# A change to a kernel

A Trainium2 kernel in Tile. Each change is traced through the code before it is run; then its result is given, and at the end why.

## The inputs

From the reference program:

~~~python
kernel_name = 'mk_macaron_d1_jaxref_r8_7cb82f'
~~~

The reference program's inputs, by name, type and shape:

~~~text
L0_attn_x: float32 [1, 2048, 128]
L0_attn_norm1_g: float32 [128]
L0_attn_norm1_b: float32 [128]
L0_attn_qkv_w: float32 [384, 128]
L0_attn_proj_w: float32 [128, 128]
L0_attn_proj_b: float32 [128]
L0_attn_norm2_g: float32 [128]
L0_attn_norm2_b: float32 [128]
L0_attn_fc1_w: float32 [512, 128]
L0_attn_fc1_b: float32 [512]
L0_attn_fc2_w: float32 [128, 512]
L0_attn_fc2_b: float32 [128]
L0_ffn_Wqkv: float32 [6, 128, 3072]
L0_ffn_q_scale: float32 [6, 64]
L0_ffn_k_scale: float32 [6, 64]
L0_ffn_Wo: float32 [6, 1024, 128]
L0_ffn_ln_g: float32 [6, 128]
L0_ffn_ln_b: float32 [6, 128]
L0_ffn_W1: float32 [6, 128, 682]
L0_ffn_b1: float32 [6, 682]
L0_ffn_W2: float32 [6, 341, 128]
L0_ffn_b2: float32 [6, 128]
~~~

## The kernel

This version passes the check below. Parts that the changes do not touch are left out, as marked.

~~~python
import math
from contextlib import ExitStack
import concourse.bass as bass
import concourse.tile as tile
from concourse import mybir
from concourse._compat import with_exitstack
F32 = mybir.dt.float32
BF16 = mybir.dt.bfloat16
AF = mybir.ActivationFunctionType
ALU = mybir.AluOpType
AX = mybir.AxisListType
PSUM = bass.MemoryType.PSUM
P = 128
N = 2048
DEPTH = 6
HEADS = 16
DH = 64
INNER = HEADS * DH
WIN = 32
CH = 512
NCH = N // CH
AC = 256
NAC = N // AC
SK = 2 * WIN
STEPS = 4
DI = 341
LASTI = DI - 2 * P
HID = 512
LN_EPS = 1e-5
POS = {
    "tabq": [(-10, 132)],
    "tabk": [(-9, 107)],
    "ss": [(-7, 133)],
    "vwin": [(-1, 143)],
    "gq0": [(-5, 12)],
    "gq1": [(-4, 2)],
    "e0": [(0, 65)],
    "e1": [(0, 66)],
    "nrm": [(1, 8)],
    "qn": [(-2, 94)],
    "ek": [(-1, 88)],
    "proj": [(-9, 127), (-8, 30), (-8, 32), (-8, 34), (-8, 35), (-8, 72)],
    "vproj": [(-2, 63), (-2, 95)],
    "norms": [(-4, 36), (-4, 55), (-4, 60)],
    "rk": [(-4, 180), (-3, 30)],
    "sk0": [(-2, 20)],
    "sk1": [(-1, 128)],
    "te": [(2, 42), (2, 43)],
    "av": [(2, 126), (2, 166), (2, 167)],
    "out": [(4, 96), (4, 98)],
    "sim": [(0, 47), (0, 48), (0, 49)],
    "ff": [(11, 78), (11, 83), (12, 124), (13, 46), (13, 112), (14, 26), (15, 121), (15, 145),
        (16, 10), (17, 118), (17, 160), (17, 172), (19, 14), (19, 40), (19, 41), (22, 101),
        (22, 162)],
    "ff2": [(11, 140), (12, 3), (13, 91), (14, 46), (14, 113), (14, 161), (15, 77), (16, 86),
        (16, 123), (16, 147), (16, 171), (16, 174), (17, 11), (17, 28), (17, 74), (17, 100),
        (17, 120)],
    "ff3": [(10, 163), (10, 164), (10, 165), (10, 170), (10, 172), (10, 176), (11, 27), (11, 93),
        (11, 102), (11, 122), (11, 125), (11, 136), (11, 138), (11, 141), (11, 147), (11, 152),
        (11, 177)],
    "start0": [(-14, 79), (-14, 105), (-13, 80), (-13, 106), (-11, 99), (-11, 173)],
    "start1": [(-10, 59), (-9, 168), (-8, 70), (-7, 6), (-7, 104), (-6, 169)],
    "start2": [(-7, 33), (-6, 13), (-6, 103), (-6, 114), (-5, 37), (-5, 44)],
    "start3": [(-5, 22), (-5, 45), (-4, 29), (-4, 64), (-3, 5), (-3, 87)],
    "sums0": [(-9, 108), (-9, 117), (-8, 71), (-8, 134), (-7, 67), (-7, 92), (-6, 23), (-6, 115)],
    "sums1": [(-1, 131), (-1, 138), (0, 51), (0, 138), (1, 73), (1, 76), (2, 129), (2, 164)],
    "sums2": [(2, 167), (2, 175), (2, 178), (2, 179), (3, 58), (3, 135), (3, 137), (4, 139)],
    "sums3": [(4, 18), (4, 24), (4, 38), (4, 68), (4, 69), (4, 82), (4, 97), (4, 157)],
    "kv": [(5, 1)],
    "outs0": [(5, 4), (5, 7), (5, 15), (5, 19), (5, 20), (6, 9), (6, 39), (6, 54), (6, 110),
        (6, 154), (6, 159), (7, 15), (7, 17), (8, 16)],
    "outs1": [(5, 8), (10, 31), (11, 85), (12, 109), (12, 142), (12, 146), (12, 153), (13, 90),
        (14, 52), (14, 111), (14, 130), (14, 151), (14, 155), (14, 156)],
    "outs2": [(5, 21), (13, 53), (13, 144), (14, 50), (14, 89), (14, 119), (14, 149), (14, 153),
        (15, 84), (15, 148), (15, 150), (16, 146), (16, 151), (16, 153)],
    "outs3": [(5, 25), (15, 81), (16, 144), (16, 146), (16, 149), (16, 151), (16, 153), (17, 75),
        (17, 75), (17, 144), (17, 147), (17, 148), (17, 158), (18, 148)],
}
EXP_LN = "natural_log_exp_and_others"
LEAD = 8
GAP = 20
@with_exitstack
def kernel_body(ctx: ExitStack, tc: tile.TileContext, a: dict, out: bass.AP):
    nc = tc.nc
    const = ctx.enter_context(tc.tile_pool(name="const", bufs=1))
    work = ctx.enter_context(tc.tile_pool(name="work", bufs=2))
    dram = ctx.enter_context(tc.tile_pool(name="dram", bufs=2, space=bass.MemoryType.DRAM))
    ps_sim = ctx.enter_context(tc.tile_pool(name="ps_sim", bufs=2, space=PSUM))
    ps_small = ctx.enter_context(tc.tile_pool(name="ps_small", bufs=5, space=PSUM))
    ps_ss = ctx.enter_context(tc.tile_pool(name="ps_ss", bufs=1, space=PSUM))
    def small(name):
        return ps_small.tile([P, CH], F32, tag="small", name=name)
    def keep(shape, name, dtype=F32, src=None):
        t = const.tile(shape, dtype, name=name)
        if src is not None:
            dims = "abc"[: len(shape) - 1]
            flat = t.rearrange(f"p {' '.join(dims)} -> p ({' '.join(dims)})") if len(dims) > 1 else t
            if dtype == F32:
                nc.sync.dma_start(flat, src)
            else:
                nc.sync.dma_start(t, src)
        return t
    def load_qk(l, g):
        w = const.tile([P, 4, P], F32, tag=f"wqk{g}", name=f"wqk{g}_{l}")
        nc.sync.dma_start(
            w,
            a["Wqk"][l % DEPTH].rearrange("p (g f) -> p g f", g=4)[:, g, :]
            .rearrange("p (u f) -> p u f", u=4),
        )
        return w
    def load_v(l, j):
        w = const.tile([P, CH], F32, tag=f"wv{j}", name=f"wv{j}_{l}")
        nc.sync.dma_start(w, a["Wv"][l % DEPTH, :, j * CH : (j + 1) * CH])
        return w
    def load_o(l):
        w = const.tile([P, 8, P], F32, tag="wo", name=f"wo_{l}")
        nc.sync.dma_start(w, a["Wo"][l % DEPTH].rearrange("(c p) f -> p c f", p=P))
        return w
    def load_ffn(l):
        w1 = const.tile([P, 2, DI], F32, tag="w1", name=f"w1_{l}")
        w2 = const.tile([P, 3, P], F32, tag="w2", name=f"w2_{l}")
        l %= DEPTH
        nc.sync.dma_start(w1, a["W1"][l].rearrange("p (s f) -> p s f", s=2))
        nc.sync.dma_start(
            w2[:, 0:2, :], a["W2"][l, 0 : 2 * P, :].rearrange("(c p) f -> p c f", p=P)
        )
        nc.sync.dma_start(w2[0:LASTI, 2, :], a["W2"][l, 2 * P : DI, :])
        return w1, w2
    xo = const.tile([P, N], F32, name="xo")
    def load_x(f):
        nc.sync.dma_start(xo[:, f * CH : (f + 1) * CH], a["xT"][:, f * CH : (f + 1) * CH])
    load_x(0)
    sq_consts = keep([P, 3, P], "sq_consts", src=a["squares"].rearrange("p a b -> p (a b)"))
    ident, hmask, rot_m = (sq_consts[:, i, :] for i in range(3))
    wqk = [load_qk(0, g) for g in range(4)]
    rot = keep([P, 2, 2, AC], "rot", src=a["rot"])
    qks = keep([P, DEPTH, 2, 2], "qks", src=a["qks"])
    sel = keep([P, 3, 32], "sel", src=a["sel"].rearrange("p a b -> p (a b)"))
    band = keep([P, 2, SK], "band", BF16, a["band"])
    ident_b = keep([P, WIN], "ident_b", BF16, a["ident_b"])
    for f in range(1, NCH):
        load_x(f)
    wv = [load_v(0, j) for j in range(2)]
    wo = load_o(0)
    lvec = keep([P, DEPTH, 9], "lvec", src=a["lvec"].rearrange("p a b -> p (a b)"))
    wf = load_ffn(0)
    avec = keep([P, 10], "avec", src=a["avec"])
    wlin = const.tile([P, 3 * P + P + 2 * HID], F32, name="wlin")
    wqkv, wproj = wlin[:, 0 : 3 * P], wlin[:, 3 * P : 4 * P]
    wf1 = wlin[:, 4 * P : 4 * P + HID]
    wf2 = wlin[:, 4 * P + HID :].rearrange("p (c f) -> p c f", c=HID // P)
    for dst, src in (
        (wqkv, a["qkv_wT"]), (wproj, a["proj_wT"]), (wf1, a["fc1_wT"]),
        (wf2, a["fc2_wT"].rearrange("(c p) f -> p c f", p=P)),
    ):
        nc.sync.dma_start(dst, src)
    mean_w = const.tile([P, P], F32, name="mean_w")
    nc.vector.memset(mean_w, 1.0 / P)
    eps = const.tile([P, 4], F32, name="eps")
    for i, val in enumerate((LN_EPS, 1e-6, LN_EPS**2, math.log(0.5))):
        nc.vector.memset(eps[:, i : i + 1], val)
    xa = const.tile([P, N + 1], F32, name="xa")
    xf = const.tile([P, N + 1], F32, name="xf")
    def no_earlier(t):
        nc.gpsimd.memset(t[64:P, 0:1], 0.0)
    no_earlier(xa)
    no_earlier(xf)
    def halves(t0, n):
        return ((slice(0, 64), slice(t0, t0 + n)), (slice(64, P), slice(t0 + 1, t0 + n + 1)))
    def tokens(f):
        return slice(f * CH, (f + 1) * CH)
    def norm(src, nm, put, first=None):
        xc = work.tile([P, CH], F32, tag="xc", name=f"xc_{nm}", bufs=3)
        mean_ps = small(f"mean_{nm}")
        nc.tensor.matmul(mean_ps, mean_w, src, start=True, stop=True)
        yield
        nc.vector.tensor_tensor(xc, mean_ps, src, ALU.subtract)
        sq = work.tile([P, CH], F32, tag="lnsq", name=f"lnsq_{nm}", bufs=2)
# ... lines 179 to 188 left out
        for i, (dst, scale, bias, add) in enumerate(kinds):
            y = work.tile([P, CH], F32, tag="lny", name=f"lny{i}_{nm}", bufs=1)
            t = work.tile([P, CH], F32, tag="lnsq", name=f"lnt{i}_{nm}", bufs=2)
# ... lines 192 to 203 left out
    def times(dst, x, t):
        nc.vector.scalar_tensor_tensor(dst, t, -3.0, x, ALU.add, ALU.mult)
    def outer(m, f):
        def put(xc, t):
            for rows, cols in halves(f * CH, CH):
                times(xa[rows, cols], xc[rows], t[rows])
        yield from norm(xo[:, tokens(f)], f"o{m}_{f}", put)
    tabs = {}
    def tables(l, s):
        t = work.tile([P, 4, AC], F32, tag="tab", name=f"tab{s}_{l}", bufs=3)
        for i, (r, half, sign) in enumerate(((0, 0, 1.0), (1, 0, 1.0), (1, 1, -1.0), (0, 1, 1.0))):
            nc.gpsimd.tensor_scalar(
                t[:, i, :], rot[:, s, r, :], qks[:, l % DEPTH, s, half : half + 1], sign,
                ALU.mult, ALU.mult,
            )
        tabs[l, s] = t
    chunks = {}
    def chunk(l, c):
        return chunks.setdefault((l, c), {"nm": f"{l}_{c}"})
    def project(l, c, g):
        d = chunk(l, c)
        nm = f"{d['nm']}_{g}"
        if g % 2 == 0:
            for qk, bufs in (("q", 2), ("k", 3)):
                d[qk, g // 2] = work.tile(
                    [P, 2, 2, AC], F32, tag=f"ab{qk}", name=f"ab{qk}_{nm}", bufs=bufs
                )
        xs = xa[:, c * AC : (c + 1) * AC]
        both = []
        for s in range(2):
            ps = small(f"p{s}_{nm}")
            both.append(ps.rearrange("p (u t) -> p u t", u=2))
            for u in range(2):
                nc.tensor.matmul(
                    both[s][:, u, :], wqk[g][:, 2 * s + u, :], xs, start=True, stop=True
                )
        if c == NAC - 1 and l + 1 < 2 * DEPTH:
            wqk[g] = load_qk(l + 1, g)
        yield
        def rotate(s):
            prod = work.tile([P, 2, 2, AC], F32, tag="prod", name=f"prod{s}_{nm}", bufs=2)
            nc.vector.tensor_tensor(
                prod,
                both[s].unsqueeze(2).to_broadcast([P, 2, 2, AC]),
                tabs[l, s].rearrange("p (u v) t -> p u v t", u=2),
                ALU.mult,
            )
            nc.gpsimd.tensor_tensor(
                d["qk"[s], g // 2][:, :, g % 2, :], prod[:, 0], prod[:, 1], ALU.add
            )
        def square(s):
            sq = work.tile([P, 2, AC], F32, tag="sq", name=f"sq{s}_{nm}", bufs=4)
            nc.scalar.activation(sq, both[s], AF.Square)
            d["sq", g, s] = sq[:, 0, :]
            return sq
        rotate(0)
        yield
# ... lines 261 to 268 left out
    def square_sums(l, c, g2):
        d = chunk(l, c)
        if g2 == 0:
            d["ss"] = ps_ss.tile([P, 2, AC], F32, tag="ss", name=f"ss_{d['nm']}")
        for u in range(4):
            nc.tensor.matmul(
                d["ss"][32 * u : 32 * u + 32, 0, :], sel[:, g2, :],
                d["sq", 2 * g2 + u % 2, u // 2],
                start=(g2 == 0), stop=(g2 == 1),
            )
    def values_proj(l, c, i):
# ... lines 280 to 282 left out
        nm = f"{d['nm']}_{i}"
        if j == 0:
            d["v", t] = work.tile([P, INNER], F32, tag="v", name=f"v_{nm}", bufs=3)
        v = d["v", t]
        ps = small(f"pv_{nm}")
# ... lines 288 to 292 left out
    def values_windows(l, c, t):
        d = chunk(l, c)
        ti = 2 * c + t
        nm = f"{d['nm']}_{t}"
        v = d["v", t]
        w = work.tile([P, 3, CH], F32, tag="vw", name=f"vw_{nm}", bufs=2)
        vp = None if ti == 0 else d["v", 0] if t else chunks[l, c - 1]["v", 1]
        for u in range(2):
# ... lines 301 to 303 left out
            else:
                nc.sync.dma_start(w[r : r + 32, 0, :], vp[96:P, cols])
            nc.sync.dma_start(w[r + 32 : r + 64, 0, :], v[0:32, cols])
            nc.sync.dma_start(w[r : r + 64, 1, :], v[32:96, cols])
            nc.sync.dma_start(w[r : r + 64, 2, :], v[64 - r : P - r, cols])
        d["vs", t] = [
            [w[0:64, 0], v[0:64, 0:CH], w[0:64, 1], w[0:64, 2]],
            [w[64:P, 0], w[64:P, 2], w[64:P, 1], v[64:P, CH:]],
        ]
    def gather(l, c, qk, g2):
        d = chunk(l, c)
        off = 0 if qk == "q" else WIN
        if g2 == 0:
            d["h" + qk] = work.tile(
                [P, 8, off + AC], F32, tag=f"h{qk}", name=f"h{qk}_{d['nm']}"
            )
        for j in range(2):
            src = d[qk, g2][64 * j : 64 * j + 64]
            first = 4 * g2 + 2 * j
            if qk == "q":
                nc.sync.dma_start(
                    d["hq"][:, first : first + 2, :].rearrange("p i t -> p (i t)"),
                    src.rearrange("p u i t -> p u (i t)"),
                )
            else:
                for i in range(2):
                    nc.sync.dma_start(d["hk"][:, first + i, WIN:], src[:, :, i, :])
    def norms(l, c):
        d = chunk(l, c)
        ss = d["ss"]
        nc.vector.tensor_scalar(ss[:, 0, :], ss[:, 0, :], 2.0**18 * 1e-24, None, ALU.max)
        yield
        nc.scalar.activation(ss[:, 1, :], ss[:, 0, :], AF.Ln)
        nc.scalar.activation(ss[:, 1, :], ss[:, 1, :], AF.Exp, scale=-0.5)
        rn = work.tile([P, AC], F32, tag="rn", name=f"rn_{d['nm']}", bufs=1)
        nc.scalar.activation(rn, ss[:, 1, :], AF.Square)
        yield
        nc.vector.scalar_tensor_tensor(rn, rn, -0.5, ss[:, 0, :], ALU.mult, ALU.mult)
        nc.vector.scalar_tensor_tensor(rn, rn, 1.5, ss[:, 1, :], ALU.add, ALU.mult)
        d["rn"] = rn
    def query_norms(l, c):
        d = chunk(l, c)
        nt = small(f"nt_{d['nm']}")
        for t in range(2):
            nc.tensor.matmul(
                nt[:, HEADS * t : HEADS * t + HEADS],
                d["rn"][:, t * P : (t + 1) * P], sel[:, 2, 0:HEADS],
                start=True, stop=True,
            )
        rq = work.tile([P, 2, HEADS], F32, tag="rq", name=f"rq_{d['nm']}", bufs=2)
        nc.vector.tensor_copy(rq.rearrange("p t h -> p (t h)"), nt[:, 0 : 2 * HEADS])
        d["rq"] = rq
    def spread_norms(l, c):
        d = chunk(l, c)
        out = dram.tile([2, 2, 4, AC], F32, tag="rk", name=f"rkd_{d['nm']}")
        for i in range(2):
            row = 64 + 32 * i
            nc.sync.dma_start(out[:, i], d["rn"][row : row + 8, :])
        yield
        r = work.tile([P, 4, AC], F32, tag="rk", name=f"rk_{d['nm']}", bufs=1)
        src = out.rearrange("a b j t -> j (a b) t")
        for j in range(4):
            nc.sync.dma_start(
                r[32 * j : 32 * j + 32], src[j : j + 1].to_broadcast([32, 4, AC])
            )
        d["rk"] = r
    def scale_keys(l, c, g2):
        d = chunk(l, c)
        k = d["k", g2].rearrange("p u i t -> p u (i t)")
        r = d["rk"][:, 2 * g2 : 2 * g2 + 2, :].rearrange("p i t -> p (i t)")
        nc.vector.tensor_tensor(k, k, r.unsqueeze(1).to_broadcast([P, 2, CH]), ALU.mult)
        gather(l, c, "k", g2)
    def earlier_keys(l, c):
        d = chunk(l, c)
        first = d["hk"][:, :, 0:WIN]
        if c == 0:
            nc.gpsimd.memset(first, 0.0)
            return
        ps = small(f"pk_{d['nm']}")
        ps3 = ps[:, 0 : 8 * WIN].rearrange("p (h t) -> p h t", h=8)
        nc.tensor.matmul(ps3, rot_m, chunks[l, c - 1]["hk"][:, :, AC:], start=True, stop=True)
        nc.scalar.copy(first, ps3)
    def similarities(l, c, step):
        d = chunk(l, c)
        t, h8 = divmod(step, 2)
        nm = f"{d['nm']}_{step}"
        sims = [ps_sim.tile([P, CH], F32, tag="sim", name=f"sim_{nm}_{p}") for p in range(2)]
        peaks = [s[:, 4 * SK : 4 * SK + 4] for s in sims]
        sims = [s[:, 0 : 4 * SK].rearrange("p (i k) -> p i k", k=SK) for s in sims]
        masks = [(0, b) for b in range(4)] + [(1, 0)] * (2 * c + t == 0)
        for m, b in masks:
            for par in range(2):
                rows = slice(64 * par, 64 * par + 64)
                nc.tensor.matmul(
                    sims[par][WIN * b : WIN * b + WIN], ident_b[rows, :],
                    band[rows, m, :].unsqueeze(1).to_broadcast([64, 4, SK]),
                    start=(m == 0), stop=False, skip_group_check=True,
                )
        for i in range(4):
            for b in range(4):
                for par in range(2):
                    rows = slice(64 * par, 64 * par + 64)
                    at = t * P + WIN * b
                    nc.tensor.matmul(
                        sims[par][WIN * b : WIN * b + WIN, i, :],
                        d["hq"][rows, 4 * h8 + i, at : at + WIN],
                        d["hk"][rows, 4 * h8 + i, at : at + SK],
                        start=False, stop=True, skip_group_check=True,
                    )
        d["sims", step] = sims
        st8 = work.tile([P, 2, 4, 2], F32, tag="st8", name=f"st8_{nm}", bufs=3)
        d["st8", step] = st8
        rq = d["rq"][:, t, 8 * h8 : 8 * h8 + 8].rearrange("p (i r) -> p i r", r=2)
        for par in range(2):
            yield
            nc.vector.tensor_reduce(peaks[par], sims[par], AX.X, ALU.max, negate=True)
            nc.vector.tensor_tensor(st8[:, 0, :, par], peaks[par], rq[:, :, par], ALU.mult)
    def exponentials(l, c, step, par):
        d = chunk(l, c)
        t, h8 = divmod(step, 2)
        if par == 0:
            d["e", step] = work.tile(
                [P, 4, 2, SK], F32, tag="e", name=f"e_{d['nm']}_{step}", bufs=3
            )
        e, st8 = d["e", step], d["st8", step]
        rq = d["rq"][:, t, 8 * h8 : 8 * h8 + 8].rearrange("p (i r) -> p i r", r=2)
        for i in range(4):
            nc.scalar.activation(
                e[:, i, par, :], d["sims", step][par][:, i, :], AF.Exp,
                bias=st8[:, 0, i, par : par + 1],
                scale=rq[:, i, par : par + 1],
                accum_out=st8[:, 1, i, par : par + 1],
            )
    def normalised(l, c, step):
        d = chunk(l, c)
        st8 = d["st8", step]
        nc.vector.reciprocal(st8[:, 1], st8[:, 1])
        ef = d["e", step].rearrange("p i r k -> p (i r) k")
        nc.gpsimd.tensor_tensor(
            ef, ef,
            st8[:, 1].rearrange("p i r -> p (i r)").unsqueeze(2).to_broadcast([P, 8, SK]),
            ALU.mult,
        )
    def transposed(l, c, step):
        d = chunk(l, c)
        nm = f"{d['nm']}_{step}"
        te = small(f"te_{nm}")
# ... lines 451 to 456 left out
        eT = work.tile([P, 4, P], F32, tag="eT", name=f"eT_{nm}")
        d["eT", step] = eT
        nc.vector.tensor_copy(eT, te3)
    def values(l, c, step):
        d = chunk(l, c)
        t, h8 = divmod(step, 2)
        nm = f"{d['nm']}_{step}"
        if h8 == 0:
            d["oT", t] = work.tile([P, 2, 2, 2, P], F32, tag="oT", name=f"oT_{nm}", bufs=2)
        av = [
            small(f"av{u}_{nm}")[:, 0 : 2 * P].rearrange("p (m q) -> p m q", q=P)
            for u in range(2)
        ]
# ... lines 470 to 501 left out
    def feed_forward(layer, f):
        nonlocal wf
        l = layer % DEPTH
        nm = f"{layer}_{f}"
        t0 = f * CH
        x = None
        def put(xc, t):
            nonlocal x
            x = xc
            times(x, x, t)
            nc.gpsimd.tensor_scalar(
                x, x, lvec[:, l, 0:1], lvec[:, l, 1:2], ALU.mult, ALU.add
            )
        yield from norm(xf[:, tokens(f)], nm, put)
        yield
        w1, w2 = wf
        h = work.tile([P, 3, CH], F32, tag="h", name=f"h_{nm}", bufs=1)
        for j in range(3):
            r = P if j < 2 else LASTI
            ps = [small(f"pf_{nm}_{j}_{s}") for s in range(2)]
            for s in (1, 0):
                nc.tensor.matmul(
                    ps[s][:r], w1[:, s, j * P : j * P + r], x, start=True, stop=True
                )
            yield
            nc.scalar.preload_act_table_set("gelu_and_others")
            gate = work.tile([P, CH], F32, tag="gate", name=f"gate_{nm}_{j}", bufs=1)
            nc.scalar.activation(
                gate[:r], ps[1][:r], AF.Gelu, bias=lvec[:r, l, 6 + j : 7 + j]
            )
            nc.scalar.preload_act_table_set(EXP_LN)
            yield
            nc.vector.scalar_tensor_tensor(
                h[:r, j, :], ps[0][:r], lvec[:r, l, 3 + j : 4 + j], gate[:r],
                ALU.add, ALU.mult,
            )
            yield
        y = small(f"yf_{nm}")
        for j in range(3):
            r = P if j < 2 else LASTI
            nc.tensor.matmul(y, w2[:r, j, :], h[:r, j, :], start=(j == 0), stop=(j == 2))
        if f == NCH - 1 and layer + 1 < 2 * DEPTH:
            wf = load_ffn(layer + 1)
        yield
        final = l + 1 == DEPTH
        if final:
            x = work.tile([P, CH], F32, tag="gate", name=f"last_{nm}", bufs=1)
        for rows, cols in halves(t0, CH):
            nc.vector.scalar_tensor_tensor(
                x[rows] if final else xa[rows, cols],
                y[rows], lvec[rows, l, 2:3], xf[rows, cols], ALU.add, ALU.add,
            )
        if final:
            at = tokens(f)
            nc.vector.scalar_tensor_tensor(xo[:, at], x, 0.5, xo[:, at], ALU.mult, ALU.add)
            if layer + 1 == 2 * DEPTH:
                nc.sync.dma_start(out[:, at], xo[:, at])
    lin = {}
    def elu1(dst, src, lo):
        nc.vector.tensor_scalar(lo, src, 0.0, None, ALU.min)
        nc.scalar.activation(lo, lo, AF.Exp)
        nc.vector.scalar_tensor_tensor(dst, src, 0.0, lo, ALU.max, ALU.add)
    def scaled(first, at):
        def put(xc, t):
            lin[at] = xc
            times(xc, xc, t)
            nc.gpsimd.tensor_scalar(
                xc, xc, avec[:, first : first + 1], avec[:, first + 1 : first + 2],
                ALU.mult, ALU.add,
            )
        return put
    def linear_sums(f):
        then = scaled(0, ("hn", f))
        once = xf[:, tokens(f)]
        def put(xc, t2, t):
            times(once, once, t)
            then(xc, t2)
        yield from norm(xo[:, tokens(f)], f"ol_{f}", put, first=once)
        yield
        hn = lin["hn", f]
        ps = small(f"plq_{f}")
        nc.tensor.matmul(ps, wqkv[:, 0:P], hn, start=True, stop=True)
        lo = work.tile([P, CH], F32, tag="gate", name=f"lo_{f}", bufs=1)
        elu1(xa[:, f * CH + 1 : (f + 1) * CH + 1], ps, lo)
        yield
        if f == 0:
            lin["kv"] = ps_ss.tile([P, 2, AC], F32, tag="ss", name="kv_ps")
        kv_ps = lin["kv"].rearrange("p a t -> p (a t)")
        kvs = []
        for i in range(2):
            ps = small(f"plkv_{f}_{i}").rearrange("p (j u d) -> p j u d", j=2, u=2)
            for j in range(2):
                blk = 2 * i + j
# ... lines 595 to 597 left out
            kv = work.tile([P, 2, CH], F32, tag="prod", name=f"lkv_{f}_{i}", bufs=2)
# ... lines 599 to 612 left out
    def linear_kv():
        kv_ps = lin["kv"].rearrange("p a t -> p (a t)")
        t = work.tile([P, 2, P], F32, tag="rn", name="wl_kv", bufs=1)
        kv, km = t[:, 0], t[:, 1]
        nc.vector.scalar_tensor_tensor(kv, kv_ps[:, 0:P], -1.0, hmask, ALU.mult, ALU.mult)
        ksum = work.tile([P, 1], F32, tag="rstd", name="wl_ksum", bufs=2)
        nc.vector.tensor_copy(ksum, kv_ps[:, P : P + 1])
        nc.vector.tensor_scalar(km, hmask, ksum, None, ALU.mult)
        lin["w"] = kv, km
    def linear_out(f):
        kv, km = lin["w"]
        q, x = xa[:, f * CH + 1 : (f + 1) * CH + 1], xf[:, tokens(f)]
        den, num = small(f"pld_{f}"), small(f"pln_{f}")
        nc.tensor.matmul(den, km, q, start=True, stop=True)
        nc.tensor.matmul(num, kv, q, start=True, stop=True)
        y = work.tile([P, CH], F32, tag="lnsq", name=f"ly_{f}", bufs=2)
        nc.scalar.activation(y, den, AF.Ln, bias=eps[:, 1:2])
        nc.scalar.activation(y, y, AF.Exp, scale=-1.0)
        nc.vector.scalar_tensor_tensor(den, den, 1e-6, y, ALU.add, ALU.mult)
        nc.vector.scalar_tensor_tensor(y, den, -2.0, y, ALU.add, ALU.mult)
        z = work.tile([P, CH], F32, tag="gate", name=f"lz_{f}", bufs=1)
        nc.vector.tensor_tensor(z, num, y, ALU.mult)
        yp = small(f"ply_{f}")
        nc.tensor.matmul(yp, wproj, z, start=True, stop=True)
        nc.vector.scalar_tensor_tensor(x, yp, avec[:, 2:3], x, ALU.add, ALU.add)
        nc.gpsimd.tensor_tensor(xo[:, tokens(f)], xo[:, tokens(f)], x, ALU.add)
        yield
        yield from norm(x, f"l2_{f}", scaled(3, ("hn2", f)))
# ... lines 641 to 643 left out
        hs = [
            work.tile([P, 2, CH], F32, tag="prod", name=f"lh_{f}_{i}", bufs=2) for i in range(2)
# ... lines 646 to 666 left out
    def at(step, pos, fn, *args):
        plan.setdefault(step, []).append((pos, len(plan.get(step, ())), fn, args))
    def more(gen):
        next(gen, None)
    def pieces(gen, t0, places):
        for step, pos in places:
            at(t0 + step, pos, more, gen)
    per = STEPS * NAC
    for l in range(2 * DEPTH):
        base = per * l + (GAP if l >= DEPTH else 0)
        def put(key, t0, fn, *args):
            places = POS[key]
            if len(places) > 1:
                pieces(fn(*args), t0, places)
            else:
                at(t0 + places[0][0], places[0][1], fn, *args)
        put("tabq", base, tables, l, 0)
        put("tabk", base, tables, l, 1)
        for c in range(NAC):
# ... lines 686 to 689 left out
            for g2 in range(2):
                put("ss", t0 + 2 * g2, square_sums, l, c, g2)
                put("gq" + "01"[g2], t0, gather, l, c, "q", g2)
                put("sk" + "01"[g2], t0, scale_keys, l, c, g2)
            for t in range(2):
                put("vwin", t0 + 2 * t, values_windows, l, c, t)
                put("out", t0 + 2 * t, output, l, c, t)
            put("norms", t0, norms, l, c)
            put("rk", t0, spread_norms, l, c)
            put("qn", t0, query_norms, l, c)
            put("ek", t0, earlier_keys, l, c)
            for s in range(STEPS):
                put("sim", t0 + s, similarities, l, c, s)
                put("e0", t0 + s, exponentials, l, c, s, 0)
                put("e1", t0 + s, exponentials, l, c, s, 1)
                put("nrm", t0 + s, normalised, l, c, s)
                put("te", t0 + s, transposed, l, c, s)
                put("av", t0 + s, values, l, c, s)
        for f in range(NCH):
            key = "ff"
            if l % DEPTH == DEPTH - 1 and f >= 2:
                key = f"ff{f}"
# ... lines 712 to 723 left out
def _shape_constants():
    import ml_dtypes
    import numpy as np
    freqs = np.arange(0, DH, 2, dtype=np.float64)
    inv = 1.0 / 10000.0 ** (freqs / DH)
    base = (freqs + 0.4 * DH) / (1.4 * DH)
    t = np.arange(AC, dtype=np.float64)[None, :]
    ang = inv[:, None] * t
    scale = base[:, None] ** ((t - AC // 2) / (WIN // 2))
    cos, sin = np.cos(ang), np.sin(ang)
    rot = np.stack(
        [
            np.stack([8.0 * cos * scale, 8.0 * sin * scale], 1),
            np.stack([cos / scale, sin / scale], 1),
        ],
        1,
    )
    rot *= 2.0**9
    rot = np.tile(rot.reshape(32, -1), (4, 1)).astype(np.float32)
    back = base ** (AC / (WIN // 2))
    c, s = np.diag(back * np.cos(AC * inv)), np.diag(back * np.sin(AC * inv))
    one = np.block([[c, -s], [s, c]]).reshape(2, 32, 2, 32).transpose(1, 0, 3, 2).reshape(64, 64)
    rot_m = np.kron(np.eye(2), one)
    i, j = np.arange(WIN)[:, None], np.arange(SK)[None, :]
    near = (j >= i) & (j <= i + WIN)
    off = np.stack([~near, near & (j < WIN)], 1)
    band = np.zeros((2, 2 * WIN, 2, SK), np.float32)
    band[:, :WIN] = np.where(off, -(2.0**100), 0.0)
    band = band.reshape(P, 2, SK).astype(ml_dtypes.bfloat16)
    ident_b = np.tile(np.eye(2 * WIN, WIN), (2, 1)).astype(ml_dtypes.bfloat16)
    r = np.arange(P)
    squares = np.stack(
        [r[:, None] == r[None, :], r[:, None] // 8 == r[None, :] // 8, rot_m], 1
    ).astype(np.float32)
    sel = np.zeros((P, 3, 32), np.float32)
    for i in range(2):
        sel[r, i, 4 * i + r // 32] = 2.0**18
    for h in range(HEADS):
        sel[32 * (h // 2 % 2) + 4 * (h // 8) + 2 * (h // 4 % 2) + h % 2, 2, h] = 1.0
    return {
        "rot": rot,
        "band": band,
        "ident_b": ident_b,
        "squares": squares,
        "sel": sel,
    }
def _laid_out(i):
    import numpy as np
    g = {k: np.asarray(v) for k, v in i.items()}
    a = _shape_constants()
    a["xT"] = g["L0_attn_x"][0].T
    w = g["L0_ffn_Wqkv"]
    qk = w[:, :, : 2 * INNER].reshape(DEPTH, P, 2, 2, 2, 2, 2, 2, 32)
# ... lines 777 to 783 left out
    qks = np.stack([g["L0_ffn_q_scale"], g["L0_ffn_k_scale"]], 1).reshape(DEPTH, 2, 2, 32)
    a["qks"] = np.tile(qks.transpose(3, 0, 1, 2).reshape(32, -1), (4, 1))
# ... lines 786 to 791 left out
    lvec = [g["L0_ffn_ln_g"][:, None], g["L0_ffn_ln_b"][:, None], g["L0_ffn_b2"][:, None], b1]
# ... lines 793 to 799 left out
def kernel(**inputs):
# ... lines 801 to 805 left out
    for name, v in _laid_out(inputs).items():
        arrays[f"in_{name}"] = v
        aps[name] = nc.dram_tensor(
            f"in_{name}", v.shape, mybir.dt.from_np(v.dtype), kind="ExternalInput"
        ).ap()
    out = nc.dram_tensor("out_xT", (P, N), F32, kind="ExternalOutput").ap()
# ... lines 812 to 816 left out
~~~

## The check

Each version is built for the chip and then run in the instruction-level simulator with its race detector on. The run must end, and the outputs must be finite and agree with the reference within bounds. A version can fail by a data race, a semaphore race, a deadlock, NaN or inf, wrong values, a read of memory that it has not written, or a refusal by the build. The simulator fills memory that was never written with NaN and refuses most reads of bytes that still belong to an earlier tile. Tile gives a tile its slot at its first write; tiles of one tag take their slots in the order in which the code first writes them, while other ready work may be reordered; a deadlock over slots is found when the kernel is built. The race detector takes semaphore waits and drains, with what follows from them, as order. Queue order serves between TensorE's matmuls and transposes, except in the row-tile case below; on another engine it does not order a compute instruction's write after an earlier compute instruction's read, whatever the distance. It also counts as data races, when nothing orders them, two engines on one PSUM bank and 32-partition quadrant, reads included; two matmuls from different row tiles of one tiling mode into one bank and quadrant; and two Pool instructions in which different Q7 cores both read or both write the same 16 partitions, the cores being counted from each operand's start partition. A wait on an engine's compute instruction covers its earlier compute instructions. Most reads of SBUF or PSUM bytes last written under another tensor's name are refused, padding included.

## Change 1, to the kernel above

~~~diff
--- before.py
+++ after.py
@@ -28,8 +28,8 @@
 HID = 512
 LN_EPS = 1e-5
 POS = {
-    "tabq": [(-10, 132)],
-    "tabk": [(-9, 107)],
+    "tabq": [(-11, 150), (-10, 165)],
+    "tabk": [(-9, 30), (-9, 150)],
     "ss": [(-7, 133)],
     "vwin": [(-1, 143)],
     "gq0": [(-5, 12)],
@@ -38,7 +38,6 @@
     "e1": [(0, 66)],
     "nrm": [(1, 8)],
     "qn": [(-2, 94)],
-    "ek": [(-1, 88)],
     "proj": [(-9, 127), (-8, 30), (-8, 32), (-8, 34), (-8, 35), (-8, 72)],
     "vproj": [(-2, 63), (-2, 95)],
     "norms": [(-4, 36), (-4, 55), (-4, 60)],
@@ -130,12 +129,12 @@
     def load_x(f):
         nc.sync.dma_start(xo[:, f * CH : (f + 1) * CH], a["xT"][:, f * CH : (f + 1) * CH])
     load_x(0)
-    sq_consts = keep([P, 3, P], "sq_consts", src=a["squares"].rearrange("p a b -> p (a b)"))
-    ident, hmask, rot_m = (sq_consts[:, i, :] for i in range(3))
+    sq_consts = keep([P, 2, P], "sq_consts", src=a["squares"].rearrange("p a b -> p (a b)"))
+    ident, hmask = (sq_consts[:, i, :] for i in range(2))
     wqk = [load_qk(0, g) for g in range(4)]
-    rot = keep([P, 2, 2, AC], "rot", src=a["rot"])
     qks = keep([P, DEPTH, 2, 2], "qks", src=a["qks"])
-    sel = keep([P, 3, 32], "sel", src=a["sel"].rearrange("p a b -> p (a b)"))
+    sel = keep([P, 2, 32], "sel", src=a["sel"].rearrange("p a b -> p (a b)"))
+    turn = keep([P, 3], "turn", src=a["turn"])
     band = keep([P, 2, SK], "band", BF16, a["band"])
     ident_b = keep([P, WIN], "ident_b", BF16, a["ident_b"])
     for f in range(1, NCH):
@@ -211,9 +210,11 @@
     tabs = {}
     def tables(l, s):
         t = work.tile([P, 4, AC], F32, tag="tab", name=f"tab{s}_{l}", bufs=3)
-        for i, (r, half, sign) in enumerate(((0, 0, 1.0), (1, 0, 1.0), (1, 1, -1.0), (0, 1, 1.0))):
+        nc.sync.dma_start(t, a["rot"][s].rearrange("p (i t) -> p i t", i=4))
+        yield
+        for i, (half, sign) in enumerate(((0, 1.0), (0, 1.0), (1, -1.0), (1, 1.0))):
             nc.gpsimd.tensor_scalar(
-                t[:, i, :], rot[:, s, r, :], qks[:, l % DEPTH, s, half : half + 1], sign,
+                t[:, i, :], t[:, i, :], qks[:, l % DEPTH, s, half : half + 1], sign,
                 ALU.mult, ALU.mult,
             )
         tabs[l, s] = t
@@ -224,9 +225,10 @@
         d = chunk(l, c)
         nm = f"{d['nm']}_{g}"
         if g % 2 == 0:
-            for qk, bufs in (("q", 2), ("k", 3)):
+            for qk, bufs in (("q", 2), ("k", 4)):
+                width = AC + WIN * (qk == "k")
                 d[qk, g // 2] = work.tile(
-                    [P, 2, 2, AC], F32, tag=f"ab{qk}", name=f"ab{qk}_{nm}", bufs=bufs
+                    [P, 2, 2, width], F32, tag=f"ab{qk}", name=f"ab{qk}_{nm}", bufs=bufs
                 )
         xs = xa[:, c * AC : (c + 1) * AC]
         both = []
@@ -249,7 +251,7 @@
                 ALU.mult,
             )
             nc.gpsimd.tensor_tensor(
-                d["qk"[s], g // 2][:, :, g % 2, :], prod[:, 0], prod[:, 1], ALU.add
+                d["qk"[s], g // 2][:, :, g % 2, WIN * s :], prod[:, 0], prod[:, 1], ALU.add
             )
         def square(s):
             sq = work.tile([P, 2, AC], F32, tag="sq", name=f"sq{s}_{nm}", bufs=4)
@@ -312,11 +314,9 @@
         ]
     def gather(l, c, qk, g2):
         d = chunk(l, c)
-        off = 0 if qk == "q" else WIN
         if g2 == 0:
-            d["h" + qk] = work.tile(
-                [P, 8, off + AC], F32, tag=f"h{qk}", name=f"h{qk}_{d['nm']}"
-            )
+            width = AC + WIN * (qk == "k")
+            d["h" + qk] = work.tile([P, 8, width], F32, tag=f"h{qk}", name=f"h{qk}_{d['nm']}")
         for j in range(2):
             src = d[qk, g2][64 * j : 64 * j + 64]
             first = 4 * g2 + 2 * j
@@ -327,7 +327,7 @@
                 )
             else:
                 for i in range(2):
-                    nc.sync.dma_start(d["hk"][:, first + i, WIN:], src[:, :, i, :])
+                    nc.sync.dma_start(d["hk"][:, first + i, :], src[:, :, i, :])
     def norms(l, c):
         d = chunk(l, c)
         ss = d["ss"]
@@ -343,16 +343,14 @@
         d["rn"] = rn
     def query_norms(l, c):
         d = chunk(l, c)
-        nt = small(f"nt_{d['nm']}")
+        nt = small(f"nt_{d['nm']}").rearrange("p (t r) -> p t r", t=4)
         for t in range(2):
-            nc.tensor.matmul(
-                nt[:, HEADS * t : HEADS * t + HEADS],
-                d["rn"][:, t * P : (t + 1) * P], sel[:, 2, 0:HEADS],
-                start=True, stop=True,
-            )
-        rq = work.tile([P, 2, HEADS], F32, tag="rq", name=f"rq_{d['nm']}", bufs=2)
-        nc.vector.tensor_copy(rq.rearrange("p t h -> p (t h)"), nt[:, 0 : 2 * HEADS])
+            nc.tensor.transpose(nt[:, t, :], d["rn"][:, t * P : (t + 1) * P], ident)
+        rq = work.tile([P, 2, 2, 8], F32, tag="rq", name=f"rq_{d['nm']}", bufs=2)
+        nc.vector.tensor_copy(rq, nt[:, 0:2, 0:64].rearrange("p t (i r) -> p t i r", r=32)[..., 0:8])
         d["rq"] = rq
+    def step_norms(d, t, h8):
+        return d["rq"][:, t, :, 4 * h8 : 4 * h8 + 4].rearrange("p i (j r) -> p j i r", r=2)
     def spread_norms(l, c):
         d = chunk(l, c)
         out = dram.tile([2, 2, 4, AC], F32, tag="rk", name=f"rkd_{d['nm']}")
@@ -369,20 +367,20 @@
         d["rk"] = r
     def scale_keys(l, c, g2):
         d = chunk(l, c)
-        k = d["k", g2].rearrange("p u i t -> p u (i t)")
-        r = d["rk"][:, 2 * g2 : 2 * g2 + 2, :].rearrange("p i t -> p (i t)")
-        nc.vector.tensor_tensor(k, k, r.unsqueeze(1).to_broadcast([P, 2, CH]), ALU.mult)
+        k = d["k", g2]
+        r = d["rk"][:, 2 * g2 : 2 * g2 + 2, :].unsqueeze(1).to_broadcast([P, 2, 2, AC])
+        nc.vector.tensor_tensor(k[..., WIN:], k[..., WIN:], r, ALU.mult)
+        if c == 0:
+            nc.gpsimd.memset(k[..., 0:WIN], 0.0)
         gather(l, c, "k", g2)
-    def earlier_keys(l, c):
-        d = chunk(l, c)
-        first = d["hk"][:, :, 0:WIN]
-        if c == 0:
-            nc.gpsimd.memset(first, 0.0)
-            return
-        ps = small(f"pk_{d['nm']}")
-        ps3 = ps[:, 0 : 8 * WIN].rearrange("p (h t) -> p h t", h=8)
-        nc.tensor.matmul(ps3, rot_m, chunks[l, c - 1]["hk"][:, :, AC:], start=True, stop=True)
-        nc.scalar.copy(first, ps3)
+        if c + 1 < NAC:
+            last, first = k[..., AC:], chunk(l, c + 1)["k", g2][..., 0:WIN]
+            nc.vector.tensor_scalar(first, last, turn[:, 0:1], None, ALU.mult)
+            for u in range(2):
+                nc.vector.scalar_tensor_tensor(
+                    first[:, u], last[:, 1 - u], turn[:, u + 1 : u + 2], first[:, u],
+                    ALU.mult, ALU.add,
+                )
     def similarities(l, c, step):
         d = chunk(l, c)
         t, h8 = divmod(step, 2)
@@ -413,11 +411,14 @@
         d["sims", step] = sims
         st8 = work.tile([P, 2, 4, 2], F32, tag="st8", name=f"st8_{nm}", bufs=3)
         d["st8", step] = st8
-        rq = d["rq"][:, t, 8 * h8 : 8 * h8 + 8].rearrange("p (i r) -> p i r", r=2)
+        rq = step_norms(d, t, h8)
         for par in range(2):
             yield
             nc.vector.tensor_reduce(peaks[par], sims[par], AX.X, ALU.max, negate=True)
-            nc.vector.tensor_tensor(st8[:, 0, :, par], peaks[par], rq[:, :, par], ALU.mult)
+            by_twos, peak = (
+                x.rearrange("p (j i) -> p j i", j=2) for x in (st8[:, 0, :, par], peaks[par])
+            )
+            nc.vector.tensor_tensor(by_twos, peak, rq[..., par], ALU.mult)
     def exponentials(l, c, step, par):
         d = chunk(l, c)
         t, h8 = divmod(step, 2)
@@ -426,12 +427,12 @@
                 [P, 4, 2, SK], F32, tag="e", name=f"e_{d['nm']}_{step}", bufs=3
             )
         e, st8 = d["e", step], d["st8", step]
-        rq = d["rq"][:, t, 8 * h8 : 8 * h8 + 8].rearrange("p (i r) -> p i r", r=2)
+        rq = step_norms(d, t, h8)
         for i in range(4):
             nc.scalar.activation(
                 e[:, i, par, :], d["sims", step][par][:, i, :], AF.Exp,
                 bias=st8[:, 0, i, par : par + 1],
-                scale=rq[:, i, par : par + 1],
+                scale=rq[:, i // 2, i % 2, par : par + 1],
                 accum_out=st8[:, 1, i, par : par + 1],
             )
     def normalised(l, c, step):
@@ -516,24 +517,28 @@
         yield
         w1, w2 = wf
         h = work.tile([P, 3, CH], F32, tag="h", name=f"h_{nm}", bufs=1)
+        size = [P, P, LASTI]
+        def hidden(s, j):
+            ps = small(f"pf_{nm}_{j}_{s}")[: size[j]]
+            nc.tensor.matmul(ps, w1[:, s, j * P : j * P + size[j]], x, start=True, stop=True)
+            return ps
         for j in range(3):
-            r = P if j < 2 else LASTI
-            ps = [small(f"pf_{nm}_{j}_{s}") for s in range(2)]
-            for s in (1, 0):
-                nc.tensor.matmul(
-                    ps[s][:r], w1[:, s, j * P : j * P + r], x, start=True, stop=True
-                )
+            gate = hidden(1, j)
             yield
-            nc.scalar.preload_act_table_set("gelu_and_others")
-            gate = work.tile([P, CH], F32, tag="gate", name=f"gate_{nm}_{j}", bufs=1)
-            nc.scalar.activation(
-                gate[:r], ps[1][:r], AF.Gelu, bias=lvec[:r, l, 6 + j : 7 + j]
-            )
-            nc.scalar.preload_act_table_set(EXP_LN)
+            nc.vector.tensor_copy(h[: size[j], j, :], gate)
             yield
+        nc.scalar.preload_act_table_set("gelu_and_others")
+        for j in range(3):
+            hj = h[: size[j], j, :]
+            nc.scalar.activation(hj, hj, AF.Gelu, bias=lvec[: size[j], l, 6 + j : 7 + j])
+        nc.scalar.preload_act_table_set(EXP_LN)
+        yield
+        for j in range(3):
+            up = hidden(0, j)
+            yield
+            hj = h[: size[j], j, :]
             nc.vector.scalar_tensor_tensor(
-                h[:r, j, :], ps[0][:r], lvec[:r, l, 3 + j : 4 + j], gate[:r],
-                ALU.add, ALU.mult,
+                hj, up, lvec[: size[j], l, 3 + j : 4 + j], hj, ALU.add, ALU.mult
             )
             yield
         y = small(f"yf_{nm}")
@@ -545,7 +550,7 @@
         yield
         final = l + 1 == DEPTH
         if final:
-            x = work.tile([P, CH], F32, tag="gate", name=f"last_{nm}", bufs=1)
+            x = work.tile([P, 2, CH], F32, tag="prod", name=f"last_{nm}", bufs=2)[:, 0]
         for rows, cols in halves(t0, CH):
             nc.vector.scalar_tensor_tensor(
                 x[rows] if final else xa[rows, cols],
@@ -581,7 +586,7 @@
         hn = lin["hn", f]
         ps = small(f"plq_{f}")
         nc.tensor.matmul(ps, wqkv[:, 0:P], hn, start=True, stop=True)
-        lo = work.tile([P, CH], F32, tag="gate", name=f"lo_{f}", bufs=1)
+        lo = work.tile([P, 2, CH], F32, tag="prod", name=f"lo_{f}", bufs=2)[:, 0]
         elu1(xa[:, f * CH + 1 : (f + 1) * CH + 1], ps, lo)
         yield
         if f == 0:
@@ -630,7 +635,7 @@
         nc.scalar.activation(y, y, AF.Exp, scale=-1.0)
         nc.vector.scalar_tensor_tensor(den, den, 1e-6, y, ALU.add, ALU.mult)
         nc.vector.scalar_tensor_tensor(y, den, -2.0, y, ALU.add, ALU.mult)
-        z = work.tile([P, CH], F32, tag="gate", name=f"lz_{f}", bufs=1)
+        z = work.tile([P, 2, CH], F32, tag="prod", name=f"lz_{f}", bufs=2)[:, 0]
         nc.vector.tensor_tensor(z, num, y, ALU.mult)
         yp = small(f"ply_{f}")
         nc.tensor.matmul(yp, wproj, z, start=True, stop=True)
@@ -697,7 +702,6 @@
             put("norms", t0, norms, l, c)
             put("rk", t0, spread_norms, l, c)
             put("qn", t0, query_norms, l, c)
-            put("ek", t0, earlier_keys, l, c)
             for s in range(STEPS):
                 put("sim", t0 + s, similarities, l, c, s)
                 put("e0", t0 + s, exponentials, l, c, s, 0)
@@ -731,19 +735,14 @@
     ang = inv[:, None] * t
     scale = base[:, None] ** ((t - AC // 2) / (WIN // 2))
     cos, sin = np.cos(ang), np.sin(ang)
-    rot = np.stack(
-        [
-            np.stack([8.0 * cos * scale, 8.0 * sin * scale], 1),
-            np.stack([cos / scale, sin / scale], 1),
-        ],
-        1,
-    )
+    c, s = 8.0 * cos * scale, 8.0 * sin * scale
+    ck, sk = cos / scale, sin / scale
+    rot = np.stack([np.concatenate([c, s, s, c], 1), np.concatenate([ck, sk, sk, ck], 1)])
     rot *= 2.0**9
-    rot = np.tile(rot.reshape(32, -1), (4, 1)).astype(np.float32)
+    rot = np.tile(rot, (1, 4, 1)).astype(np.float32)
     back = base ** (AC / (WIN // 2))
-    c, s = np.diag(back * np.cos(AC * inv)), np.diag(back * np.sin(AC * inv))
-    one = np.block([[c, -s], [s, c]]).reshape(2, 32, 2, 32).transpose(1, 0, 3, 2).reshape(64, 64)
-    rot_m = np.kron(np.eye(2), one)
+    c, s = back * np.cos(AC * inv), back * np.sin(AC * inv)
+    turn = np.tile(np.stack([c, s, -s], 1), (4, 1)).astype(np.float32)
     i, j = np.arange(WIN)[:, None], np.arange(SK)[None, :]
     near = (j >= i) & (j <= i + WIN)
     off = np.stack([~near, near & (j < WIN)], 1)
@@ -753,15 +752,14 @@
     ident_b = np.tile(np.eye(2 * WIN, WIN), (2, 1)).astype(ml_dtypes.bfloat16)
     r = np.arange(P)
     squares = np.stack(
-        [r[:, None] == r[None, :], r[:, None] // 8 == r[None, :] // 8, rot_m], 1
+        [r[:, None] == r[None, :], r[:, None] // 8 == r[None, :] // 8], 1
     ).astype(np.float32)
-    sel = np.zeros((P, 3, 32), np.float32)
+    sel = np.zeros((P, 2, 32), np.float32)
     for i in range(2):
         sel[r, i, 4 * i + r // 32] = 2.0**18
-    for h in range(HEADS):
-        sel[32 * (h // 2 % 2) + 4 * (h // 8) + 2 * (h // 4 % 2) + h % 2, 2, h] = 1.0
     return {
         "rot": rot,
+        "turn": turn,
         "band": band,
         "ident_b": ident_b,
         "squares": squares,
~~~

### Trace

**Step 1. Hunks in order.**
- `POS`: `tabq`/`tabk` get two places; `ek` goes.
- Constants: `sq_consts` [P,2,P], `sel` [P,2,32], new `turn` [P,3]; SBUF `rot` goes.
- `tables`: generator; DMA of `rot[s]` into the `tab` tile, scaled in place on GpSimd.
- `project`: `abk` width 288, bufs 4; rotate writes `WIN * s :`.
- `gather`: `hk` copied over all 288 columns.
- `query_norms`: PE transposes into a `small` bank; `rq` [P,2,2,8]; `step_norms`.
- `scale_keys`: scales `WIN:`, memsets for c = 0, writes the next chunk's `0:WIN`; `earlier_keys` goes.
- `similarities`, `exponentials`: new `rq` indices.
- `feed_forward`: gates staged in `h`; new yields.
- `last_`, `lo_`, `lz_`: tag `gate` becomes `prod`.
- Host: `rot`, `turn`, `squares`, `sel`.

**Step 2. Tables.** Two places give two `next` calls, and the generator has two pieces. `tabs[l,0]` is set at (-10,165), `tabs[l,1]` at (-9,150). The first projection piece, at (-9,127), holds the matmuls and no read of `tabs`; `rotate(0)` follows at (-8,30). The offsets per g are in lines left out (686–689). Old order was cos·h0, sin·h0, −sin·h1, cos·h1. The new host order `[c, s, s, c]` with halves (0,0,1,1) and signs (+,+,−,+) matches. `rot[s]` is [128,1024]. The DMA first writes the `tab` slot (bufs 3); the tile replaced by `tab0_{l+1}` is `tab1_{l-1}`, finished long before.

**Step 3. Is the hidden loop over when W2 starts?** `norm` is partly left out, so its yield count n is inferred. `outer` is all of `norm`, and `start0..3` have 6 places each, so n ≤ 5; `outs` has one yield, then `norm`, consistent with any such n.
- Old yields: n + 1 + 9 + 1 = n + 11, so n + 12 pieces.
- New yields: n + 1 + 6 (gate loop) + 1 (Gelu) + 6 (up loop) + 1 = n + 15, so n + 16 pieces.
- `ff`, `ff2` and `ff3` each list 17 places and are unchanged by the diff.

With n = 5 the old count is 17, equal to the list length, which resolves the constant. The new body needs 21 calls and gets 17.

**Step 4. Cross-check of n.** Printed `norm` lines show a yield after the mean matmul. A second statistic (`lnsq`) and the `kinds` loop follow in lines left out. `start` calls run a generator needing n + 1 calls; six places give n = 5 where lists fit exactly, as they do for `norms` (2 yields, 3 places), `sim` (2, 3), `rk` (1, 2). The new body would fit 17 only with n ≤ 1. `linear_sums` has printed yields n + 2, against 8 places: n = 5 gives 7 yields and 8 pieces, again exact.

**Step 5. The 17 calls, n = 5.**
- Calls 1–5: `norm` yields. Call 6: rest of `norm`, the bare `yield`.
- Calls 7–12: gate matmul and copy for j = 0, 1, 2.
- Call 13: three Gelus.
- Call 14: `up` j = 0; 15: multiply j = 0; 16: `up` j = 1; 17: multiply j = 1.
- Never traced: j = 2, the W2 matmuls, `load_ffn(layer + 1)`, the writes `xa[rows, cols]`, the `xo` update and `nc.sync.dma_start(out[:, at], xo[:, at])`.

`more` is `next(gen, None)`, and `pieces` calls it once per place. Lines 712–723, which place `ff` and run the plan, are left out; no printed line drains a generator.

**Step 6. What follows?** That DMA is the only printed write of `out`, inside `if layer + 1 == 2 * DEPTH`. With the tail untraced, `out_xT` is never written. The simulator fills never-written memory with NaN, so the output is NaN throughout. On the way, `xa` keeps values from `outer`: columns 0–2047 on rows 0–63, 1–2048 on rows 64–127, column 0 from `no_earlier`. Later layers reread written bytes and stay finite. `xf` is written by `output`, left out. `h` (bufs 1) is released after its last traced reader, the j = 1 multiply, so no slot hangs. `wf` is simply never reloaded.

**Step 7. Does an earlier fault come first: the `abk` slots?** `scale_keys(c,0)` at step t0−2 names `chunk(l, c+1)["k", 0]`. With chunks 4 steps apart, projection g = 0 of c+1 starts at t0+4−9 = t0−5, so the key exists. `sk1` at (t0−1,128) needs g = 2 of c+1. If g is spaced one step, it starts at (t0−3,127) and rotates at t0−2; if it started only after `sk1`, the Python lookup would fail at build. Lines 686–689 decide. `ss` at −7 and −5 for g2 = 0, 1 supports one step per g. Live tiles: k(c,0), k(c,1), k(c+1,0), k(c+1,1), four. k(c+2,0) is first written at t0+8−8 = t0, after gather(c,0) at t0−2 and its `last` read. k(c+2,1) at t0+2 follows t0−1. Four slots suffice.

**Step 8. Who writes `k[..., 0:WIN]`?** For c = 0 the memset, before `gather`; for c ≥ 1 `scale_keys(c-1)`, four steps earlier, under the same tile. For c = 7 no forward write. Rotation: first₀ = c·last₀ + s·last₁, first₁ = c·last₁ − s·last₀. The old `rot_m` as lhsT gives out = oneᵀ·k: block row 0 of the transpose is [c, s], row 1 is [−s, c]. The signs agree. `last` is read after scaling, as the old `hk` was. All SBUF inputs start at partition 0.

**Step 9. Query norms.** The fp32 transpose gives nt[token, t, row of `rn`]. Old `sel[:,2]` took, for head h, row 32·(h//2%2) + 4·(h//8) + 2·(h//4%2) + h%2. New `rq[t,i',r]` is row 32i'+r. With h = 8·h8 + 2i + par, `rq[:, i//2, i%2, par]` is row 32·(i%2) + 4·h8 + 2·(i//2) + par, the same. `by_twos` splits i as (i//2, i%2), matching. Both transposes overwrite disjoint columns of one bank, and the copy reads only columns 0–63 of written blocks. `rn` is written on all 128 partitions.

**Step 10. Tag `prod`, PSUM, space.** `lo` is finished inside `elu1` before the two `lkv` tiles; `z` is finished before the two `lh` tiles. Rotation `prod` tiles have readers traced at once. `last_` is never traced. In `small`, the feed-forward now holds one bank across a yield instead of two. SBUF: `abk` grows 12288 → 18432 bytes (+6144); `rot` −4096, `gate` −2048, `sq_consts` −512, `sel` −128, `turn` +32: a net fall.

**Step 11. Weighing.** Steps 2 and 7–10 close. The yield count rose by four while the 17 places did not, so every feed-forward is cut short and the final store never exists. This holds on every schedule, unless a left-out line exhausts the generators. The forecast is NaN in the output; a report of unwritten memory or wrong values is the less likely form.

Verdict before the run: it produces NaN or inf (chance of passing: 7 in 100).

### Result

The version produced NaN or inf.

~~~text
output 0 (1, 2048, 128): relative error nan (under 2e-2 is asked for); farthest at (0, 0, 0): nan for -10.685501098632812; 262144 of 262144 elements are not finite
~~~

## Trying a fix

Step 5 already finds it: `feed_forward` needs 21 calls but `ff`, `ff2` and `ff3` give 17, so the store to `out` is never traced. All 262144 elements (2048 × 128) are nan from (0, 0, 0) on. Each list needs four more places.

~~~diff
--- before.py
+++ after.py
@@ -50,11 +50,14 @@
     "sim": [(0, 47), (0, 48), (0, 49)],
     "ff": [(11, 78), (11, 83), (12, 124), (13, 46), (13, 112), (14, 26), (15, 121), (15, 145),
-        (16, 10), (17, 118), (17, 160), (17, 172), (19, 14), (19, 40), (19, 41), (22, 101),
+        (16, 10), (16, 60), (17, 30), (17, 118), (17, 160), (17, 172), (18, 40), (18, 120),
+        (19, 14), (19, 40), (19, 41), (22, 101),
         (22, 162)],
     "ff2": [(11, 140), (12, 3), (13, 91), (14, 46), (14, 113), (14, 161), (15, 77), (16, 86),
-        (16, 123), (16, 147), (16, 171), (16, 174), (17, 11), (17, 28), (17, 74), (17, 100),
+        (16, 123), (16, 135), (16, 147), (16, 171), (16, 174), (17, 11), (17, 20), (17, 28),
+        (17, 50), (17, 62), (17, 74), (17, 100),
         (17, 120)],
     "ff3": [(10, 163), (10, 164), (10, 165), (10, 170), (10, 172), (10, 176), (11, 27), (11, 93),
-        (11, 102), (11, 122), (11, 125), (11, 136), (11, 138), (11, 141), (11, 147), (11, 152),
+        (11, 98), (11, 102), (11, 112), (11, 122), (11, 125), (11, 130), (11, 136), (11, 138),
+        (11, 141), (11, 144), (11, 147), (11, 152),
         (11, 177)],
     "start0": [(-14, 79), (-14, 105), (-13, 80), (-13, 106), (-11, 99), (-11, 173)],
~~~

With 21 places per list, call 20 traces the W2 matmuls and call 21 the writes of `xa` or `xo` and the final store. First and last places stay, so the order against `output` and the next projection is kept. Four extra places assume the inferred five yields of `norm`. The remaining risks are that count, a slot deadlock on `small`, `xc` or `h`, and an error in the keys or tables that the missing store hid. Chance of passing: 83 in 100.

The patched version passed the check.

The pass confirms that four more places per list let `feed_forward` reach its store; the patched version was not run on a chip. The patch cures the fault and keeps the batched Gelus and every other part of the change. The first and last places are kept, so some calls between them sit closer together. The five yields of `norm` were inferred from left-out lines. The pass shows that there are at most five, since the new body needs n + 16 calls and has 21; it does not show that there are exactly five.

## Why change 1 failed

The deciding rule is in the code: `pieces` calls `more` once per place, and `more` is `next(gen, None)`, so a generator advances only as often as it has places, and a shortfall raises no error. Before the change the old body, which needs n + 12 calls, ran to its end within its 17; with n = 5 the fit is exact.

A chip would be harmed too (not run): by the code, the program holds no store to `out_xT` and lacks every result of `feed_forward`.

The trace in hindsight. Steps 3, 5 and 6 decided it, and they hold.

The value n = 5 in steps 3 and 4 was inferred, since `norm` is partly left out. The runs only bound it: the new body falls short of 17 calls if n is at least 2, and it fits in 21 if n is at most 5. The call numbers in step 5 rest on n = 5, but for every n from 2 to 5 the last piece, with the writes of `xa` and `xo` and the store to `out`, is left untraced. Step 5 rested on the left-out plan runner draining no generator, which the all-NaN output supports. The doubt in step 7 on the spacing per g is settled as far as the lookup of `chunk(l, c + 1)["k", g2]` goes: the version built and ran. Steps 8 and 9 are supported by the pass of the patched version, which differs from the failing one only in `POS`.

To carry over. Where a kernel advances generators by one `next` per listed place, recount the yields after any edit of a generator body and compare yields plus one with the length of its place list. If the list is short, name what the untraced tail holds, the output store first.
